# A change to a kernel

A Trainium2 kernel in Tile for eight cores. Each change is traced through the code before it is run; then its result is given, and at the end why.

## The inputs

From the reference program:

~~~python
kernel_name = 'mk_cond_resid_d1_seqx_r2_f433bc'
~~~

The reference program's inputs, by name, type and shape, before any split over the cores:

~~~text
x: bfloat16 [16, 512, 512]
cond_1024: bfloat16 [16, 512]
L0_cond_position: bfloat16 [512, 8, 2]
L0_cond_mod_w: bfloat16 [512, 1536]
L0_cond_mod_b: bfloat16 [1536]
L0_cond_w_qkv: bfloat16 [512, 1536]
L0_cond_w_out: bfloat16 [512, 512]
L0_cond_q_norm_w: bfloat16 [32]
L0_cond_k_norm_w: bfloat16 [32]
~~~

## The kernel

This version passes the check below.

~~~python
import concourse.bass as bass
import concourse.tile as tile
from concourse import mybir
from concourse.masks import make_identity
BF, F16, F32 = mybir.dt.bfloat16, mybir.dt.float16, mybir.dt.float32
ALU = mybir.AluOpType
ACTF = mybir.ActivationFunctionType
AX = mybir.AxisListType
EPS = 1e-6
MS = 1.0
MESH = ("core_a", "core_b", "hbm")
def input_shard_spec():
    return {"x": (MESH, None, None), "cond_1024": (MESH, None)}
def kernel(tc, ins, outs):
    nc = tc.nc
    x, cond = ins["x"], ins["cond_1024"]
    pos, mod_w, mod_b = ins["L0_cond_position"], ins["L0_cond_mod_w"], ins["L0_cond_mod_b"]
    w_qkv, w_out = ins["L0_cond_w_qkv"], ins["L0_cond_w_out"]
    qnw, knw = ins["L0_cond_q_norm_w"], ins["L0_cond_k_norm_w"]
    out = outs[0]
    groups = [list(range(8))]
    import contextlib
    with contextlib.ExitStack() as es:
        const = es.enter_context(tc.sbuf_pool(name="const", bufs=1))
        work = es.enter_context(tc.sbuf_pool(name="work", bufs=2))
        rp = es.enter_context(tc.sbuf_pool(name="rp", bufs=3))
        big = es.enter_context(tc.sbuf_pool(name="big", bufs=2))
        ps_g = es.enter_context(tc.psum_pool(name="ps_g", bufs=2))
        ps_s = es.enter_context(tc.psum_pool(name="ps_s", bufs=2))
        ps_t = es.enter_context(tc.psum_pool(name="ps_t", bufs=2))
        nc.scalar.preload_act_table_set("natural_log_exp_and_others")
        pos_sb = const.tile([128, 4, 8, 2], BF, name="pos_sb")
        nc.scalar.dma_start(out=pos_sb[:], in_=pos.rearrange("(t p) j c -> p t j c", p=128))
        c_sb = const.tile([2, 512], BF, name="c_sb")
        nc.sync.dma_start(out=c_sb[:], in_=cond[:, :])
        x_sb = [const.tile([128, 4, 512], BF, name=f"x_sb{b}") for b in range(2)]
        nc.sync.dma_start(out=x_sb[0][:], in_=x[0].rearrange("(t p) d -> p t d", p=128))
        wrow = const.tile([1, 64], BF, name="wrow")
        nc.scalar.dma_start(out=wrow[:, 0:32], in_=qnw[:].unsqueeze(0))
        nc.scalar.dma_start(out=wrow[:, 32:64], in_=knw[:].unsqueeze(0))
        mb_sb = const.tile([1, 1536], BF, name="mb_sb")
        nc.scalar.dma_start(out=mb_sb[:], in_=mod_b[:].unsqueeze(0))
        wq_v = w_qkv.rearrange("(k p) c -> p k c", p=128)
        mw_v = mod_w.rearrange("(k p) c -> p k c", p=128)
        wq_all = const.tile([128, 2, 4, 2, 256], BF, name="wq_all")
        wq_sb = [wq_all[:, h] for h in range(2)]
        mw_ss = const.tile([128, 4, 1024], BF, name="mw_ss")
        mw_g = const.tile([128, 4, 512], BF, name="mw_g")
        wv_sb = const.tile([128, 4, 512], BF, name="wv_sb")
        wo_sb = const.tile([128, 4, 512], BF, name="wo_sb")
        for qk in range(2):
            nc.scalar.dma_start(out=wq_sb[0][:, :, qk, :], in_=wq_v[:, :, qk * 512:qk * 512 + 256])
        nc.sync.dma_start(out=mw_ss[:], in_=mw_v[:, :, 0:1024])
        nc.sync.dma_start(out=wv_sb[:], in_=wq_v[:, :, 1024:1536])
        for qk in range(2):
            nc.scalar.dma_start(out=wq_sb[1][:, :, qk, :], in_=wq_v[:, :, qk * 512 + 256:qk * 512 + 512])
        nc.sync.dma_start(out=x_sb[1][:], in_=x[1].rearrange("(t p) d -> p t d", p=128))
        nc.sync.dma_start(out=mw_g[:], in_=mw_v[:, :, 1024:1536])
        nc.sync.dma_start(out=wo_sb[:], in_=w_out.rearrange("(k p) c -> p k c", p=128))
        ident = const.tile([128, 128], F16, name="ident")
        make_identity(nc, ident[:])
        ones2 = const.tile([1, 128], BF, name="ones2")
        nc.vector.memset(ones2[:], 1.0)
        onesf = const.tile([1, 2], F16, name="onesf")
        nc.vector.memset(onesf[:], 1.0)
        eps_t = const.tile([128, 1], F32, name="eps_t")
        nc.vector.memset(eps_t[:], EPS)
        qkr = [const.tile([128, 2, 2, 64, 8], F16, name=f"qkr{t}") for t in range(4)]
        for t in range(4):
            nc.gpsimd.memset(qkr[t][:, :, :, 32:64, :].rearrange("p h i e m -> p (h i) (e m)"), 0.0)
            nc.gpsimd.memset(qkr[t][:, :, :, 32, 4:8], MS)
        vaug = [const.tile([128, 4, 16, 33], F16, name=f"vaug{b}") for b in range(2)]
        for b in range(2):
            nc.gpsimd.memset(vaug[b][:, :, :, 32:33], 1.0)
        wt = const.tile([128, 2, 32], F32, name="wt")
        def w_rep():
            w_ps = ps_g.tile([128, 2, 32], F32, name="g")
            nc.tensor.matmul(w_ps[:], lhsT=ones2[:], rhs=wrow[:].rearrange("o (a e) -> o a e", a=2), start=True, stop=True)
            nc.vector.tensor_scalar_mul(wt[:, 0, :], w_ps[:, 0, :], 32 ** -0.5)
            nc.vector.tensor_copy(wt[:, 1, :], w_ps[:, 1, :])
        ss = const.tile([128, 8, 2], F32, name="ss")
        sT = const.tile([128, 4, 2], F16, name="sT")
        def mod_path():
            cT_ps = ps_g.tile([128, 4, 2], F32, name="g")
            for k in range(4):
                nc.tensor.matmul(cT_ps[:, k, :], lhsT=c_sb[:, k * 128:(k + 1) * 128], rhs=ident[0:2, 0:2], start=True, stop=True)
            cT = const.tile([128, 8], F32, name="cT")
            nc.vector.tensor_copy(cT[:], cT_ps[:].rearrange("p k b -> p (k b)"))
            e_c = const.tile([128, 8], F32, name="e_c")
            nc.scalar.activation(out=e_c[:], in_=cT[:], func=ACTF.Exp, scale=-1.0)
            nc.vector.tensor_scalar_add(e_c[:], e_c[:], 1.0)
            nc.vector.reciprocal(e_c[:], e_c[:])
            nc.vector.tensor_mul(sT[:].rearrange("p k b -> p (k b)"), e_c[:], cT[:])
        def mod_ss():
            ss_ps = ps_g.tile([128, 8, 2], F32, name="g")
            for c in range(8):
                for k in range(4):
                    nc.tensor.matmul(ss_ps[:, c, :], lhsT=mw_ss[:, k, c * 128:(c + 1) * 128], rhs=sT[:, k, :], start=(k == 0), stop=False)
                nc.tensor.matmul(ss_ps[:, c, :], lhsT=mb_sb[:, c * 128:(c + 1) * 128], rhs=onesf[:], start=False, stop=True)
            nc.vector.tensor_copy(ss[:, 0:4, :], ss_ps[:, 0:4, :])
            nc.vector.tensor_scalar_add(ss[:, 4:8, :], ss_ps[:, 4:8, :], 1.0)
        CA = const.tile([128, 4, 32, 16], F16, name="CA")
        SB = const.tile([128, 4, 16, 16], F16, name="SB")
        cas = const.tile([128, 4, 2, 32], F32, name="cas")
        sbs = const.tile([128, 4, 2, 16], F32, name="sbs")
        wn = const.tile([128, 2, 8], F32, name="wn")
        def tables():
            nc.vector.tensor_scalar_mul(wn[:], wt[:, :, 1:16:2], -1.0)
            for qk in range(2):
                for r in range(2):
                    cosb = pos_sb[:, :, :, 0]
                    sinb = pos_sb[:, :, :, 1]
                    wb = wt[:, qk, r:16:2].unsqueeze(1).to_broadcast([128, 4, 8])
                    nc.vector.tensor_mul(cas[:, :, qk, r:16:2], cosb, wb)
                    wb2 = (wn[:, qk, :] if r == 0 else wt[:, qk, 0:16:2]).unsqueeze(1).to_broadcast([128, 4, 8])
                    nc.vector.tensor_mul(sbs[:, :, qk, r:16:2], sinb, wb2)
                nc.gpsimd.tensor_copy(cas[:, :, qk, 16:32], wt[:, qk, 16:32].unsqueeze(1).to_broadcast([128, 4, 16]))
            for t in range(4):
                for qk in range(2):
                    nc.gpsimd.tensor_copy(CA[:, t].rearrange("p e (i m) -> p e i m", i=2)[:, :, :, qk * 4:qk * 4 + 4],
                                          cas[:, t, qk, :].unsqueeze(2).unsqueeze(3).to_broadcast([128, 32, 2, 4]))
                    nc.gpsimd.tensor_copy(SB[:, t].rearrange("p e (i m) -> p e i m", i=2)[:, :, :, qk * 4:qk * 4 + 4],
                                          sbs[:, t, qk, :].unsqueeze(2).unsqueeze(3).to_broadcast([128, 16, 2, 4]))
        V, G = nc.vector, nc.gpsimd
        wc = [const.tile([128, 4, 32, 2, 8], F16, name=f"wc{h}") for h in range(2)]
        wm = [const.tile([128, 4, 16], F32, name=f"wm{h}") for h in range(2)]
        def center_mean(h):
            for qk in range(2):
                V.tensor_reduce(out=wm[h][:, :, qk * 8:qk * 8 + 8], in_=wq_sb[h][:, :, qk, :].rearrange("p k (n e) -> p k n e", e=32), op=ALU.add, axis=AX.X)
                yield
            V.tensor_scalar_mul(wm[h][:], wm[h][:], 1.0 / 32)
        def center_sub(h, k, eng):
            eng.tensor_tensor(
                out=wc[h][:, k],
                in0=wq_sb[h][:, k].rearrange("p a c -> p (a c)").rearrange("p (m i e) -> p e i m", i=2, e=32),
                in1=wm[h][:, k, :].rearrange("p (m i) -> p i m", i=2).unsqueeze(1).to_broadcast([128, 32, 2, 8]),
                op=ALU.subtract)
        def center1():
            yield from center_mean(1)
            for k in range(4):
                center_sub(1, k, G)
            yield
        hT = [const.tile([128, 4, 512], F16, name=f"hT{b}") for b in range(2)]
        LNS = {}
        def ln_stats(b):
            mv = work.tile([128, 4, 2], F32, name="mv")
            st = work.tile([128, 4, 6], F32, name="bst")
            for t in range(4):
                V.bn_stats(out=st[:, t, :], in_=x_sb[b][:, t, :])
                if t % 2:
                    yield
            for t in range(4):
                V.bn_aggr(out=mv[:, t, :], in_=st[:, t, :])
            rs = work.tile([128, 4], F32, name="rs")
            nc.scalar.activation(out=rs[:], in_=mv[:, :, 1], func=ACTF.Ln, bias=eps_t[:])
            nc.scalar.activation(out=rs[:], in_=rs[:], func=ACTF.Exp, scale=-0.5)
            LNS[b] = (mv, rs)
        def ln_xn(b, eng):
            mv, rs = LNS[b]
            xn = work.tile([128, 4, 512], F16, name="xn", bufs=1)
            if eng is V:
                nmr = work.tile([128, 4], F32, name="nmr")
                V.scalar_tensor_tensor(out=nmr[:], in0=mv[:, :, 0], scalar=-1.0, in1=rs[:], op0=ALU.mult, op1=ALU.mult)
            for t in range(4):
                if eng is V and t in (1, 3):
                    nc.scalar.activation(out=xn[:, t, :], in_=x_sb[b][:, t, :], func=ACTF.Identity, scale=rs[:, t:t + 1], bias=nmr[:, t:t + 1])
                    continue
                eng.tensor_scalar(out=xn[:, t, :], in0=x_sb[b][:, t, :], scalar1=mv[:, t, 0:1], scalar2=rs[:, t:t + 1], op0=ALU.subtract, op1=ALU.mult)
            LNS[b] = xn
        def ln_hT(b, act_ks):
            xn = LNS[b]
            for k in range(4):
                tp = ps_g.tile([128, 512], F16, name="g")
                for t in range(4):
                    nc.tensor.transpose(tp[:, t * 128:(t + 1) * 128], xn[:, t, k * 128:(k + 1) * 128], ident[:])
                if k in act_ks:
                    nc.scalar.activation(out=hT[b][:, k, :], in_=tp[:], func=ACTF.Identity, scale=ss[:, 4 + k, b:b + 1], bias=ss[:, k, b:b + 1])
                else:
                    V.tensor_scalar(out=hT[b][:, k, :], in0=tp[:], scalar1=ss[:, 4 + k, b:b + 1], scalar2=ss[:, k, b:b + 1], op0=ALU.mult, op1=ALU.add)
                yield
        def ln1():
            yield from ln_stats(1)
            yield
            ln_xn(1, G)
            yield
        def qk_rope(b, t, h, eng, gap=2):
            ps = ps_g.tile([128, 512], F32, name="g")
            for k in range(4):
                nc.tensor.matmul(ps[:], lhsT=hT[b][:, k, t * 128:(t + 1) * 128], rhs=wc[h][:, k].rearrange("p e a n -> p (e a n)"), start=(k == 0), stop=(k == 3))
            qf = rp.tile([128, 32, 16], F16, name="qf")
            nc.scalar.copy(out=qf[:].rearrange("p e n -> p (e n)"), in_=ps[:])
            sq = rp.tile([128, 32, 16], BF, name="sq")
            nc.scalar.activation(out=sq[:].rearrange("p e n -> p (e n)"), in_=ps[:], func=ACTF.Square)
            t1 = rp.tile([128, 32, 16], F16, name="t1")
            t2 = rp.tile([128, 8, 2, 16], F16, name="t2")
            sbv = SB[:, t].rearrange("p (j r) n -> p j r n", r=2)
            qv = qf[:, 0:16, :].rearrange("p (j r) n -> p j r n", r=2)
            def rot():
                eng.tensor_mul(t1[:], qf[:], CA[:, t])
                for r in range(2):
                    eng.tensor_mul(t2[:, :, r, :], qv[:, :, 1 - r, :], sbv[:, :, r, :])
            def rot2():
                eng.tensor_add(t1[:, 0:16, :], t1[:, 0:16, :], t2[:].rearrange("p j r n -> p (j r) n"))
            for _ in range(gap):
                yield
            rot()
            var = rp.tile([128, 16], F32, name="var")
            V.tensor_reduce(out=var[:], in_=sq[:].rearrange("p e n -> p n e"), op=ALU.add, axis=AX.X)
            rot2()
            for _ in range(gap):
                yield
            rstd = rp.tile([128, 16], F16, name="rstd")
            lnv = rp.tile([128, 16], F32, name="lnv")
            nc.scalar.activation(out=lnv[:], in_=var[:], func=ACTF.Ln, bias=eps_t[:], scale=1.0 / 32)
            nc.scalar.activation(out=rstd[:], in_=lnv[:], func=ACTF.Exp, scale=-0.5)
            yield
            eng.tensor_mul(qkr[t][:, h, :, 0:32, :], t1[:].rearrange("p e (i m) -> p i e m", i=2),
                           rstd[:].rearrange("p (i m) -> p i m", i=2).unsqueeze(2).to_broadcast([128, 2, 32, 8]))
            yield
        QK = {}
        def qk_T(b, h):
            for pp in range(2):
                for qk in range(2):
                    tl = big.tile([128, 2, 512], F16, name=f"T{h}{qk}{pp}")
                    tp = ps_g.tile([128, 2, 512], F16, name="g")
                    for t in range(4):
                        for i in range(2):
                            m = qk * 4 + pp * 2 + i
                            nc.tensor.transpose(
                                tp[:, i, t * 128:(t + 1) * 128],
                                qkr[t][:, h].rearrange("p i e m -> p (i e) m")[:, :, m],
                                ident[:])
                    V.tensor_copy(tl[:], tp[:])
                    for i in range(2):
                        QK[b, qk, h * 4 + pp * 2 + i] = (tl, i)
                    yield
        def v_proj(b):
            for t in range(4):
                ps = ps_g.tile([128, 512], F32, name="g")
                for k in range(4):
                    nc.tensor.matmul(ps[:], lhsT=hT[b][:, k, t * 128:(t + 1) * 128], rhs=wv_sb[:, k, :], start=(k == 0), stop=(k == 3))
                nc.scalar.copy(out=vaug[b][:, t, :, 0:32], in_=ps[:].rearrange("p (h e) -> p h e", e=32))
                yield
        wob = [const.tile([128, 4, 512], F16, name=f"wob{b}") for b in range(2)]
        def gate(b):
            srep = work.tile([128, 4, 128], F16, name="srep", bufs=1)
            G.tensor_copy(srep[:], sT[:, :, b:b + 1].to_broadcast([128, 4, 128]))
            yield
            ps = ps_g.tile([128, 512], F32, name="g")
            for k in range(4):
                nc.tensor.matmul(ps[:], lhsT=srep[:, k, :], rhs=mw_g[:, k, :], start=(k == 0), stop=False)
            nc.tensor.matmul(ps[:], lhsT=ones2[:], rhs=mb_sb[:, 1024:1536], start=False, stop=True)
            g = work.tile([128, 512], F32, name="gate", bufs=1)
            nc.scalar.copy(out=g[:], in_=ps[:])
            for k in range(4):
                G.tensor_mul(wob[b][:, k, :], wo_sb[:, k, :], g[:])
            yield
        osb = [const.tile([128, 4, 512], F16, name=f"osb{b}") for b in range(2)]
        class Unit:
            def __init__(self, b, pr, qts):
                self.b, self.pr, self.qts = b, pr, qts
                self.nq = len(qts)
                self.q0, self.W = qts[0] * 128, len(qts) * 128
                self.g = 512 // self.W
            def S(self, j):
                if j == 0:
                    (self.qT, self.qi), (self.kT, self.ki) = QK[self.b, 0, self.pr], QK[self.b, 1, self.pr]
                    self.nm = rp.tile([128, 2, self.nq], F16, name=f"nm{self.nq}")
                qt = self.qts[j]
                s = ps_s.tile([128, 2, 512], F32, name="s")
                for i in range(2):
                    r = slice(64 * i, 64 * i + 64)
                    nc.tensor.matmul(s[:, i, :], lhsT=self.qT[r, self.qi, qt * 128:(qt + 1) * 128], rhs=self.kT[r, self.ki, :], start=True, stop=True)
                V.tensor_reduce(out=self.nm[:, :, j], in_=s[:], op=ALU.max, axis=AX.X, negate=True)
            def M(self):
                nq = self.nq
                mp = ps_t.tile([2 * nq, 128], F16, name="st")
                nc.tensor.transpose(mp[:], self.nm[:].rearrange("p i j -> p (i j)"), ident[:])
                mr = rp.tile([2 * nq, 128], F16, name=f"mr{nq}")
                nc.scalar.copy(out=mr[:], in_=mp[:])
                for i in range(2):
                    nc.sync.dma_start(out=self.qT[64 * i + 32:64 * i + 33, self.qi, self.q0:self.q0 + self.W].rearrange("o (j p) -> o j p", p=128), in_=mr[i * nq:(i + 1) * nq, :])
            def E(self, n):
                g, W, q0 = self.g, self.W, self.q0
                if n == 0:
                    self.PT = work.tile([128, 4, 2, 512], F16, name="PT")
                k0 = n * g
                for i in range(2):
                    r = slice(64 * i, 64 * i + 64)
                    st = ps_t.tile([128, g, W], F32, name="st")
                    for u in range(g):
                        nc.tensor.matmul(st[:, u, :], lhsT=self.kT[r, self.ki, (k0 + u) * 128:(k0 + u + 1) * 128], rhs=self.qT[r, self.qi, q0:q0 + W], start=True, stop=True)
                    nc.scalar.activation(out=self.PT[:, k0:k0 + g, i, 0:W], in_=st[:], func=ACTF.Exp)
            def PV(self):
                nq = self.nq
                o = ps_g.tile([128, nq, 2, 33], F32, name="g")
                for j in range(nq):
                    for i in range(2):
                        for kt in range(4):
                            nc.tensor.matmul(o[:, j, i, :], lhsT=self.PT[:, kt, i, j * 128:(j + 1) * 128], rhs=vaug[self.b][:, kt, self.pr * 2 + i, :], start=(kt == 0), stop=(kt == 3))
                rr = rp.tile([128, nq, 2], F32, name=f"rr{nq}")
                V.reciprocal(rr[:], o[:, :, :, 32])
                V.tensor_tensor(
                    out=osb[self.b][:, self.qts[0]:self.qts[0] + nq, self.pr * 64:self.pr * 64 + 64].rearrange("p t (i e) -> p t i e", i=2),
                    in0=o[:, :, :, 0:32], in1=rr[:].unsqueeze(3).to_broadcast([128, nq, 2, 32]), op=ALU.mult)
        spare = [mw_ss[:].rearrange("p k c -> p (k c)").rearrange("p (r t f) -> p r t f", r=8, t=1),
                 wq_all[:].rearrange("p h k a c -> p (h k a c)").rearrange("p (r t f) -> p r t f", r=8, t=1)]
        def ev_for(nq):
            if nq == 1:
                return spare.pop()
            return big.tile([128, 8, nq, 512], BF, name="ev", bufs=1)[:]
        def finish(b, qts):
            nq = len(qts)
            y = work.tile([128, nq, 512], BF, name=f"y{nq}")
            for j, t in enumerate(qts):
                tp = ps_g.tile([128, 4, 128], F16, name="g")
                for k in range(4):
                    nc.tensor.transpose(tp[:, k, :], osb[b][:, t, k * 128:(k + 1) * 128], ident[:])
                oT = work.tile([128, 4, 128], F16, name="oT")
                V.tensor_copy(oT[:], tp[:])
                yield
                ps = ps_g.tile([128, 512], F32, name="g")
                for k in range(4):
                    nc.tensor.matmul(ps[:], lhsT=oT[:, k, :], rhs=wob[b][:, k, :], start=(k == 0), stop=(k == 3))
                V.tensor_tensor(out=y[:, j, :], in0=ps[:], in1=x_sb[b][:, t, :], op=ALU.add)
                yield
            ev = ev_for(nq)
            with tc.collective(replica_groups=groups, shared_outs=[ev], sems=1) as cc:
                (recv,) = cc.sems
                inc = cc.remote_dma_broadcast_einops(ev, y[:], remote_sem=recv, repeat="R p t f -> S p R t f")
                cc.wait_inc(recv, inc, acquire=[ev])
            q0 = qts[0] * 128
            for j in range(nq):
                nc.gpsimd.dma_start(
                    out=out[:, q0 + j * 128:q0 + (j + 1) * 128, :].rearrange("(r b) p d -> p b r d", b=2)[:, b],
                    in_=ev[:, :, j, :])
        ALL = [0, 1, 2, 3]
        def run(*gens):
            gens = list(gens)
            while gens:
                for g in list(gens):
                    if next(g, "end") == "end":
                        gens.remove(g)
        def chain(*gens):
            for g in gens:
                yield from g
        def stagger(*gens):
            live = []
            gens = list(gens)
            while gens or live:
                if gens:
                    live.append(gens.pop(0))
                for g in list(live):
                    if next(g, "end") == "end":
                        live.remove(g)
                yield
        def every(k, *gens):
            live, gens, n = [], list(gens), 0
            while gens or live:
                if gens and n % k == 0:
                    live.append(gens.pop(0))
                n += 1
                for g in list(live):
                    if next(g, "end") == "end":
                        live.remove(g)
                yield
        def delay(n, gen):
            for _ in range(n):
                yield
            yield from gen
        units = [Unit(0, pr, ALL) for pr in range(8)]
        for qts in ([0, 1], [2, 3]):
            units += [Unit(1, pr, qts) for pr in range(8)]
        fills = {
            0: lambda: chain(every(2, *[qk_rope(0, t, 1, G) for t in range(4)]), qk_T(0, 1)),
            1: lambda: qt0,
            2: lambda: v_proj(0),
            3: lambda: chain(ln1(), delay(2, ln_hT(1, (0, 1, 2, 3)))),
            19: lambda: gate(0),
            13: lambda: chain(every(3, *[qk_rope(1, t, 0, G) for t in range(4)]), qk_T(1, 0)),
            22: lambda: chain(every(2, *[qk_rope(1, t, 1, V if t == 3 else G) for t in range(4)]), qk_T(1, 1)),
            34: lambda: v_proj(1),
            42: lambda: chain(finish(0, [0, 1]), gate(1), finish(0, [2, 3])),
        }
        ET = mybir.EngineType
        with tc.manual_schedule(engines={ET.PE, ET.Activation, ET.DVE}):
            mod_path()
            w_rep()
            tables()
            run(ln_stats(0))
            mod_ss()
            ln_xn(0, V)
            run(center_mean(0), ln_hT(0, (0, 1, 3)))
            for k in range(4):
                center_sub(0, k, G if k == 3 else V)
            run(center1())
            run(every(1, *[qk_rope(0, t, 0, V, gap=1) for t in range(4)]))
            qt0 = qk_T(0, 0)
            next(qt0)
            next(qt0)
            idx = 0
            LE = lambda un: 4
            sched = {}
            for u, un in enumerate(units):
                for j in range(un.nq):
                    sched.setdefault(idx, [[], [], [], []])[3].append(lambda un=un, j=j: un.S(j))
                    idx += 1
                last = idx - 1
                nE = 4 // un.g
                sched.setdefault(last + 2, [[], [], [], []])[0].append(lambda un=un: un.M())
                for n in range(nE):
                    sched.setdefault(last + LE(un) + n * un.nq // nE, [[], [], [], []])[2].append(lambda un=un, n=n: un.E(n))
                pvi = last + LE(un) + un.nq + 1
                sched.setdefault(pvi, [[], [], [], []])[1].append(lambda un=un, u=u: (un.PV(), done.append(u)))
            done = []
            live = []
            fin = {15: [[0, 1]], 23: [[2], [3]]}
            for i in range(max(sched) + 1):
                if i in fills:
                    live.append(fills[i]())
                for grp in [sched.get(i, [[], [], [], []])[q] for q in (3, 1, 0, 2)]:
                    for f in grp:
                        f()
                for u in [u for u in fin if u in done]:
                    live.append(chain(*[finish(1, q) for q in fin.pop(u)]))
                for g in list(live):
                    if next(g, "end") == "end":
                        live.remove(g)
            run(*live)
~~~

## The check

Each version is built for the chip and then run in the instruction-level simulator with its race detector on. The run must end, and the outputs must be finite and agree with the reference within bounds. A version can fail by a data race, a semaphore race, a deadlock, NaN or inf, wrong values, a read of memory that it has not written, or a refusal by the build. The simulator fills memory that was never written with NaN and refuses most reads of bytes that still belong to an earlier tile. Tile gives a tile its slot at its first write; tiles of one tag take their slots in the order in which the code first writes them, while other ready work may be reordered; a deadlock over slots is found when the kernel is built.

## Change 1, to the kernel above

~~~diff
--- before.py
+++ after.py
@@ -368,19 +368,22 @@
             for _ in range(n):
                 yield
             yield from gen
-        units = [Unit(0, pr, ALL) for pr in range(8)]
+        units = [Unit(0, pr, ALL) for pr in range(8)] + [Unit(1, pr, ALL) for pr in range(4)]
         for qts in ([0, 1], [2, 3]):
-            units += [Unit(1, pr, qts) for pr in range(8)]
+            units += [Unit(1, pr, qts) for pr in range(4, 8)]
         fills = {
             0: lambda: chain(every(2, *[qk_rope(0, t, 1, G) for t in range(4)]), qk_T(0, 1)),
             1: lambda: qt0,
             2: lambda: v_proj(0),
-            3: lambda: chain(ln1(), delay(2, ln_hT(1, (0, 1, 2, 3)))),
-            19: lambda: gate(0),
-            13: lambda: chain(every(3, *[qk_rope(1, t, 0, G) for t in range(4)]), qk_T(1, 0)),
-            22: lambda: chain(every(2, *[qk_rope(1, t, 1, V if t == 3 else G) for t in range(4)]), qk_T(1, 1)),
-            34: lambda: v_proj(1),
-            42: lambda: chain(finish(0, [0, 1]), gate(1), finish(0, [2, 3])),
+            7: lambda: chain(ln1(), delay(1, ln_hT(1, (0, 1, 2, 3)))),
+            16: lambda: chain(every(3, *[qk_rope(1, t, 0, G) for t in range(4)])),
+            20: lambda: gate(0),
+            29: lambda: qk_T(1, 0),
+            33: lambda: v_proj(1),
+            32: lambda: chain(every(3, *[qk_rope(1, t, 1, G) for t in range(4)])),
+            42: lambda: chain(finish(0, [0, 1]), finish(0, [2, 3])),
+            44: lambda: qk_T(1, 1),
+            48: lambda: gate(1),
         }
         ET = mybir.EngineType
         with tc.manual_schedule(engines={ET.PE, ET.Activation, ET.DVE}):
@@ -414,11 +417,11 @@
                 sched.setdefault(pvi, [[], [], [], []])[1].append(lambda un=un, u=u: (un.PV(), done.append(u)))
             done = []
             live = []
-            fin = {15: [[0, 1]], 23: [[2], [3]]}
+            fin = {15: [[0, 1]], 19: [[2], [3]]}
             for i in range(max(sched) + 1):
                 if i in fills:
                     live.append(fills[i]())
-                for grp in [sched.get(i, [[], [], [], []])[q] for q in (3, 1, 0, 2)]:
+                for grp in [sched.get(i, [[], [], [], []])[q] for q in (3,2,0,1)]:
                     for f in grp:
                         f()
                 for u in [u for u in fin if u in done]:
~~~

### Trace

1. The diff, in order.
   - `units`: batch 1, pairs 0–3 become four-tile units (nq=4). Pairs 4–7 stay as two-tile units (nq=2). There are 20 units in place of 24. Tags touched include `PT`, `st`, `nm`, `mr`, `rr`.
   - `fills`: `ln1`/`ln_hT`, the batch 1 ropes, `qk_T(1, ·)`, `v_proj(1)` and both gates move. Touched: `hT[1]`, `qkr`, the `T{h}{qk}{pp}` tiles, `vaug[1]`, `wob`.
   - `fin`: the key 23 becomes 19.
   - The order within one step goes from `(3, 1, 0, 2)` = S, PV, M, E to `(3,2,0,1)` = S, E, M, PV.

2. Schedule numbers. Units 0–11 have nq=4, and unit u has S at 4u..4u+3, so last=4u+3. W=512 gives g=1 and nE=4. M is at last+2, E(n) at last+4+n, and PV at last+4+4+1=last+9. Units 12–19 have nq=2, W=256, g=2 and nE=2. Their E steps are last+4 and last+5, and PV is at last+7. Unit 12 has S at 48 and 49, unit 13 at 50 and 51, unit 14 at 52 and 53, unit 15 at 54 and 55, and unit 19 at 62 and 63. The key 19 in `fin` is therefore the last unit, and 15 is the last unit with tiles [0,1]. The `fin` keys agree with the new list.

3. First trips. Unit 0: S 0–3, M 5, E 7–10, PV 12. Unit 1: E 11–14, PV 16. Unit 2: E starts at 15. `PT` comes from `work` with two slots, so unit 2 needs unit 0's tile to be finished. PV(0) at 12 precedes 15. In general E0(u+2) is at 4u+15 and PV(u) at 4u+12, so the long units have a margin of three steps even with PV last in a step.

4. Do batch 1's inputs exist at the new places? `ln1` starts at 7: statistics at 7, 8 and 9, `ln_xn` at 10, one delay step at 11, and `ln_hT` for k=0..3 at 12..15. The first rope matmul on `hT[1]` is at 16. That closes with one step to spare.

5. Does `qk_T(1, 0)` at 29 follow all its writers? `every(3, ...)` starts ropes at 16, 19, 22 and 25. With gap=2 a rope takes one `next` to each of two yields, then `rot` on the third, a yield on the fourth, `rstd` on the fifth, and `eng.tensor_mul(qkr[t][:, h, :, 0:32, :], ...)` on the sixth. For t=3 that is step 25+5=30. The first piece of `qk_T(1, 0)` (pp=0, qk=0) runs at 29 and transposes `qkr[3][:, 0]`. In the code's order that read precedes the write at 30, so it gets the values left by `qk_rope(0, 3, 0, ...)`. Tile's tracking keeps that order as a read followed by an overwrite, so there is no race. The Q columns of the fourth tile for pairs 0 and 1 of batch 1 would be batch 0's. The second piece, at 30, comes after the rope in `live` and is right. This is a finite-value fault, if the kernel reaches a run.

6. The same for `qk_T(1, 1)` at 44. Ropes start at 32, 35, 38 and 41, and the t=3 write is at 46. Pieces at 44 (Q, pp=0) and 45 (K, pp=0) read old `qkr[3][:, 1]`. The piece at 46 runs after the write. This is a second instance of the same fault.

7. The border from long to short units, for `PT`. Unit 10 has last=43 and PV at 52. Unit 11 has last=47: E at 51, 52, 53 and 54, PV at 56. Unit 12 has last=49: M 51, E at 53 and 54, PV 56. Unit 13 has last=51: M 53, E at 55 and 56, PV 58. Unit 14 has last=53: M 55.
   First writes of `PT` fall at 51 (unit 11), 53 (unit 12) and 55 (unit 13). Unit 12 takes unit 10's slot, freed by PV at 52. Unit 13 takes unit 11's slot, which only the matmuls of PV(11) at 56 free. So the first Exp of E(13, 0) must wait for PE work that stands later in the code. Can PE reach it?

8. PE's order from there, with S, E, M, PV in each step:
   - 55: S(15, 1); E(13, 0) for i=0 and i=1; M(14).
   - 56: S(16, 0); E(13, 1); PV(11); PV(12).
   
   `st = ps_t.tile([128, g, W], F32, name="st")` and `mp = ps_t.tile([2 * nq, 128], F16, name="st")` share one tag with `bufs=2`. E(13, 0) takes both slots. Each is released only after its reader, `nc.scalar.activation(out=self.PT[...], in_=st[:], func=ACTF.Exp)`, and both activations write unit 13's `PT`, which has no slot yet. The next PE entry with that tag is the transpose of M(14) into `mp`, which needs one of those slots. PV(11) stands behind it.

9. Could there be a third place for `mp`? PSUM has 8 banks of 2 KiB per partition, as the Trainium skill's PSUM page states. `g` uses two, `s` (4 KiB each) four, and `st` two. All eight are taken and `ps_t` has exactly two slots, so no spare exists.

10. Could PE run PV(11) ahead of M(14)? The block opens with `tc.manual_schedule(engines={ET.PE, ET.Activation, ET.DVE})`, which puts these engines in the written order. The Trainium skill's TensorE page adds that only weight loads are pulled ahead and that matmuls keep program order. M(14) therefore blocks PV(11). If M(14) were out of the way, E(13, 1) at 56 would also need an `st` slot before PV(11).

11. Cross-check against the passing code, whose border has the same step numbers. Unit 7 has PV at 31+9=40, and unit 9's E(0) is at 35+4=39, one step too early there too. At 39 the old order is S, PV, M, E, so M(10) stands before E(9, 0). At 40 it is S(12, 0), then PV(7) and PV(8), then E(9, 1). Between E(9, 0) and PV(7) no scheduled item takes tag `st`, since S uses `ps_s` and the reduction is on DVE. PV(7) thus issues, frees `PT`, and the waiting Exp proceeds. The old order resolves the count, and the changed order puts M(14) and E(13, 1) between the two.

12. The cycle in full: Exp of E(13, 0) waits for the `PT` slot of unit 11; that slot waits for PV(11); PV(11) is behind M(14) on PE; M(14) waits for an `st` slot; that slot waits for Exp of E(13, 0). No timing of DMA or GpSimd enters it.

13. Remaining places. `v_proj(1)` runs at 33–36, before PV(8) at 44. `gate(0)` at 20 precedes `finish(0, ...)` at 42, and PV(7) at 40 precedes it too. `gate(1)` starts at 48 and `finish(1, ...)` can start only after PV(15) at 55+7=62. These close.

14. Weighing. The stale `qkr[3]` reads of steps 5 and 6 would give wrong values, but only in a run. The cycle of step 12 is over slots and fixed by the written order, and such a deadlock is found when the kernel is built, so it is met first. The expected result is a deadlock.

Verdict before the run: it deadlocks (chance of passing: 2 in 100).

### Result

The version deadlocked.

~~~text
concourse.bass_interp.DeadlockException: Deadlock detected!
Tile PT_2085 (needed by I-2089, InstActivation from kernel.py::293) is waiting for a slot of tag 'PT' (without tag= or offset=, a tile's tag is its name) of pool 'work' (bufs=2); all of that tag's slots are held by PT_1977, PT_2047.
Tile st_2094 (needed by I-2095, InstMatmult from kernel.py::278) is waiting for a slot of tag 'st' (without tag= or offset=, a tile's tag is its name) of pool 'ps_t' (bufs=2); all of that tag's slots are held by st_2086, st_2090.
If the tiles on a line above must be live at the same time, raise bufs= for their tag or give some of them another tag.
Core 0, ins I-2093, InstActivation from kernel.py::293 deadlocked waiting for instruction I-2089, InstActivation from kernel.py::293 to start in instruction I-2093
Core 0, ins I-2097, InstTensorCopy from kernel.py::280 deadlocked waiting for instruction I-2095, InstMatmult from kernel.py::278 to complete in instruction I-2097
Core 0, ins I-2097, InstTensorCopy from kernel.py::280 deadlocked waiting for instruction I-2093, InstActivation from kernel.py::293 to start in instruction I-2097
Core 0, ins I-2098, InstDMACopy from kernel.py::282 deadlocked waiting for instruction I-2097, InstTensorCopy from kernel.py::280 to complete in instruction I-2098
Core 0, ins I-2099, InstDMACopy from kernel.py::282 deadlocked waiting for instruction I-2097, InstTensorCopy from kernel.py::280 to complete in instruction I-2099
Core 0, ins I-2102, InstMatmult from kernel.py::273 deadlocked waiting for instruction I-2095, InstMatmult from kernel.py::278 to start in instruction I-2102
Core 0, ins I-2103, InstMatmult from kernel.py::273 deadlocked waiting for instruction I-2102, InstMatmult from kernel.py::273 to start in instruction I-2103
Core 0, ins I-2104, InstTensorReduce from kernel.py::274 deadlocked waiting for instruction I-2102, InstMatmult from kernel.py::273 to complete in instruction I-2104
[cut]
~~~

## Trying a fix

Steps 8 and 12 found it: PT_2085 is unit 13's, PT_1977 and PT_2047 are units 11's and 12's, and st_2094 is M(14)'s, behind st_2086 and st_2090. PV must come before M and E. Steps 5 and 6 also need their transposes moved to 30 and 46.

~~~diff
--- before.py
+++ after.py
@@ -379,9 +379,9 @@
             16: lambda: chain(every(3, *[qk_rope(1, t, 0, G) for t in range(4)])),
             20: lambda: gate(0),
-            29: lambda: qk_T(1, 0),
+            30: lambda: qk_T(1, 0),
             33: lambda: v_proj(1),
             32: lambda: chain(every(3, *[qk_rope(1, t, 1, G) for t in range(4)])),
             42: lambda: chain(finish(0, [0, 1]), finish(0, [2, 3])),
-            44: lambda: qk_T(1, 1),
+            46: lambda: qk_T(1, 1),
             48: lambda: gate(1),
         }
@@ -422,5 +422,5 @@
                 if i in fills:
                     live.append(fills[i]())
-                for grp in [sched.get(i, [[], [], [], []])[q] for q in (3,2,0,1)]:
+                for grp in [sched.get(i, [[], [], [], []])[q] for q in (3, 1, 0, 2)]:
                     for f in grp:
                         f()
~~~

At 55, M(14) now precedes E(13, 0); at 56 only S(16, 0), with its own tag, stands before PV(11), which frees PT. No fill is live at 55. The transposes at 30 and 46 follow the rope writes of the same steps, and their pp=0 pieces finish at 31 and 47, before S at 32 and 48. These margins are exact. A fault in the late collectives that the deadlock hid is the remaining risk; passing is likely. Chance of passing: 86 in 100.

The patched version passed the check.

The run confirms that the three edits together pass, though not on a chip; no edit was tested alone. The patch cures the cycle and gives up the change's group order. "PV must come before M and E" is false: M must precede E, and PV must precede E; step 56 holds no M, so the order of PV and M is free there. Steps 5 and 6 need only that the last rope write stand before the first transpose, so moving the transposes is one way: for step 6, the ropes at 32 could start two steps earlier instead. That was not tried, and in the patched `fills` the key 30 is already taken by `qk_T(1, 0)`, so a second entry under it would replace the first.

## Why change 1 failed

The rule comes from the code and the message: on an in-order engine, a slot's releasing instruction must not stand behind one that waits for that slot, even when it waits by way of another tag's slot. The old group order protected these lines, with M before E and PV before E in each step.

For the `qkr` tiles, a read takes its values from the writes that stand before it in the code, and a later write waits for the read, so a transpose placed ahead of its rope's last write reads batch 0's values without a race.

On a chip. The build stops while the instructions are being ordered, so no program exists and nothing reaches a chip.

On a chip. The build stops while the instructions are being ordered, so no program exists and nothing reaches a chip.

The trace in hindsight. Steps 7, 8 and 12 decided it. The "same step numbers" of step 11 holds for the spacing only, since the border there is at 39 and 40 and here at 55 and 56.

Step 10 inferred the effect of `manual_schedule`; I-2102 waiting for I-2095 to start agrees with it. Step 11's explanation of the old order is borne out by the patched version, which takes that order back and passes.

The second fault, steps 5 and 6, was never seen in a run, because the build stopped first. The patched version moves both transposes in the same try, so its pass does not show by itself what the stale reads would have done.

To carry over. When a change reorders stages inside a software-pipelined step, find each place where a tag's slots are all held, such as a border where unit length changes, and check on the in-order engine that the release of a full tag comes before the next instruction needing a slot held by the waiting consumer. When a change splits a chain of producer and reader into separate start steps, recount the producer's last write against the reader's first step.
